# A change to a kernel

A Trainium2 kernel in Tile for eight cores. Each change is traced through the code before it is run; then its result is given, and at the end why.

## The inputs

From the reference program:

~~~python
kernel_name = 'mk_decoder_preln_d1_seqx_r8_41138e'
~~~

The reference program's inputs, by name, type and shape, before any split over the cores:

~~~text
x: bfloat16 [32, 64, 512]
ctx_1024: bfloat16 [32, 64, 128]
mask_SxS2_ff0: bfloat16 [64, 64]
L0_attn_in_proj_w: bfloat16 [18560, 512]
L0_attn_conv_w: bfloat16 [10240, 1, 4]
L0_attn_conv_b: bfloat16 [10240]
L0_attn_dt_bias: bfloat16 [128]
L0_attn_A_log: bfloat16 [128]
L0_attn_D: bfloat16 [128]
L0_attn_norm_w: bfloat16 [8192]
L0_attn_out_w: bfloat16 [512, 8192]
L0_ffn_A: bfloat16 [4, 16, 512]
L0_ffn_B: bfloat16 [4, 512, 16]
L0_ffn_Wr: bfloat16 [4, 512]
~~~

## The kernel

This version passes the check below. Parts that the changes do not touch are left out, as marked.

~~~python
import concourse.bass as bass
from concourse import mybir
from concourse.masks import make_identity
AF = mybir.ActivationFunctionType
ALU = mybir.AluOpType
AX = mybir.AxisListType
BF = mybir.dt.bfloat16
F32 = mybir.dt.float32
CORES = ("core_a", "core_b", "hbm")
GROUPS = [list(range(8))]
EPS = 1e-5
def input_shard_spec():
    return {
        "x": (CORES, None, None),
        "ctx_1024": (CORES, None, None),
        "L0_attn_dt_bias": (CORES,),
        "L0_attn_A_log": (CORES,),
        "L0_attn_D": (CORES,),
        "L0_attn_norm_w": (CORES,),
        "L0_attn_out_w": (None, CORES),
    }
def kernel(tc, ins, outs):
# ... lines 23 to 28 left out
    V, S, G, T = nc.vector, nc.scalar, nc.gpsimd, nc.tensor
    from contextlib import ExitStack
    with ExitStack() as es:
        cst = es.enter_context(tc.sbuf_pool(name="cst", bufs=1))
        wk = es.enter_context(tc.sbuf_pool(name="wk", bufs=2))
# ... lines 34 to 37 left out
        def psA(shape, dt=F32, name="psA"):
            return pp.tile(shape, dt, tag="A", bufs=2, name=name)
        def psS(shape, dt=F32, name="psS"):
            return pp.tile(shape, dt, tag="S", bufs=2, name=name)
        x_raw = cst.tile([128, 2, 512], BF, name="x_raw")
# ... lines 43 to 45 left out
        w_raw = raw.tile([128, 18, 512], BF, name="w_raw")
        wdt_raw = raw.tile([16, 512], BF, name="wdt_raw")
        cw = cst.tile([128, 10, 4], BF, name="cw")
        cbBC = cst.tile([128, 2], BF, name="cbBC")
# ... lines 50 to 60 left out
        cbx = cst.tile([128, 8, 64], BF, name="cbx")
        V.memset(cbx[:], 0.0)
        dtb = cst.tile([128, 16], BF, name="dtb")
        alog = cst.tile([128, 16], BF, name="alog")
        dsk = cst.tile([128, 8], BF, name="dsk")
# ... lines 66 to 69 left out
        nw = cst.tile([128, 8], BF, name="nw")
        cbT = cst.tile([128, 8], BF, name="cbT")
        ctxr = cst.tile([128, 4, 128], BF, name="ctxr")
        msk = cst.tile([128, 64], BF, name="msk")
        fa = cst.tile([68, 512], BF, name="fa")
        fb = cst.tile([128, 4, 4, 16], BF, name="fb")
        ident = cst.tile([128, 128], BF, name="ident")
        make_identity(nc, ident[:])
        mhalf = cst.tile([128, 1], F32, name="mhalf")
        pmh = cst.tile([128, 2], F32, name="pmh")
# ... lines 80 to 82 left out
        trig = cst.tile([128, 128], BF, name="trig")
# ... lines 84 to 86 left out
        tri = cst.tile([128, 64], BF, name="tri")
# ... lines 88 to 91 left out
        onez = cst.tile([128, 64], BF, name="onez")
# ... lines 93 to 95 left out
        XP, BP = [], []
        for b in range(2):
            t_ = cst.tile([128, 8, 8, 67], BF, name=f"xp{b}")
            G.memset(t_[:, :, :, 0:3], 0.0)
            XP.append(t_)
            t2 = cst.tile([128, 2, 8, 67], BF, name=f"bp{b}")
# ... lines 102 to 104 left out
        Aneg = cst.tile([128, 16], F32, name="Aneg")
        dum = cst.tile([128, 1], F32, name="dum")
        def ln_stats(src, n=128, st=None):
            mv = wk.tile([n, 2], F32, tag="ln_mv", name="ln_mv")
            rs = wk.tile([n, 1], F32, tag="ln_rs", name="ln_rs")
            if st is None:
                st = wk.tile([n, 6], F32, tag="ln_st", name="ln_st")
                V.bn_stats(st[:], src)
            V.bn_aggr(mv[:], st[:])
            V.tensor_scalar(rs[:], mv[:, 1:2], EPS, None, op0=ALU.add)
            G.tensor_tensor(rs[:], rs[:], mhalf[0:n, :], op=ALU.pow)
            return mv, rs
        def ln_apply(src, dst, mv, rs):
            V.tensor_scalar(dst, src, mv[:, 0:1], rs[:, 0:1], op0=ALU.subtract, op1=ALU.mult)
        xn = raw.tile([128, 2, 512], BF, name="xn")
        snd = [raw.tile([128, 2, 4, 64], BF, name=f"snd{q}") for q in range(2)]
        xT = [cst.tile([128, 8, 4, 64], BF, name=f"xT{q}") for q in range(4)]
# ... lines 122 to 124 left out
        WT = cst.tile([128, 4, 18, 128], BF, name="WT")
        WdT = cst.tile([128, 4, 16], BF, name="WdT")
        npr = [0]
        def warm0(n, w, mov):
            wt = psA([64, 512], F32, name="wt")
            for _ in range(n):
                T.matmul(wt[:], w, mov, start=True, stop=True)
        warm0(8, cbx[:, 0, :], cbx[:].rearrange("p c d -> p (c d)"))
        def wprep(c):
            tp = pp.tile([128, 4, 128], BF, tag=("S", "E")[npr[0] // 2 % 2], bufs=2, name="tp")
            for k in range(4):
                T.transpose(tp[:, k, :], w_raw[:, c, 128 * k:128 * k + 128], ident[:])
            if npr[0] % 2:
                S.copy(WT[:, :, c, :], tp[:])
            else:
                V.tensor_copy(WT[:, :, c, :], tp[:])
            npr[0] += 1
        def ln_own(pc):
            ln_apply(x_raw[:, pc, :], xn[:, pc, :], *ln_stats(x_raw[:, pc, :]))
# ... lines 144 to 168 left out
        I2 = cst.tile([128, 64], BF, name="I2")
        V.tensor_tensor(I2[:], ident[:, 0:64], ident[:, 64:128], op=ALU.add)
        I4 = cst.tile([128, 32], BF, name="I4")
# ... lines 172 to 182 left out
        dts = [cst.tile([128, 8, 2, 8], F32, name=f"dt2{pc}") for pc in range(2)]
        dAs = [cst.tile([128, 8, 16], BF, name=f"dA{pc}") for pc in range(2)]
        def dtcalc(pc):
# ... lines 186 to 193 left out
            v = wk.tile([128, 8, 16], F32, name="dtv", bufs=1)
            V.tensor_tensor(v[:], pd[:], dtb[:].unsqueeze(1).broadcast_to([128, 8, 16]), op=ALU.add)
            dt = wk.tile([128, 8, 16], F32, name="dt", bufs=1)
# ... lines 197 to 208 left out
        cwf = cst.tile([128, 2, 4], F32, name="cwf")
        V.tensor_copy(cwf[:], cw[:, 8:10, :])
        cbf = cst.tile([128, 2], F32, name="cbf")
        dgx = cst.tile([128, 4, 8, 64], BF, name="dgx")
# ... lines 213 to 215 left out
        triE = cst.tile([128, 64, 8], BF, name="triE")
        V.tensor_copy(triE[:], tri[:].unsqueeze(2).broadcast_to([128, 64, 8]))
        DI = cst.tile([128, 8, 64], BF, name="DI")
        G.tensor_tensor(DI[:], I2[:].unsqueeze(1).broadcast_to([128, 8, 64]),
                        dsk[:].unsqueeze(2).broadcast_to([128, 8, 64]), op=ALU.mult)
        OWT = cst.tile([128, 8, 4, 128], BF, name="OWT")
        nwf = cst.tile([128, 8], F32, name="nwf")
        cwx = cst.tile([128, 8, 4], F32, name="cwx")
        cbTf = cst.tile([128, 8], F32, name="cbTf")
        NOFF = 2
        UP = cst.tile([128, 2 * NOFF, 8, 64], BF, name="up")
        def owprep():
            V.tensor_copy(nwf[:], nw[:])
            V.tensor_copy(cwx[:], cw[:, 0:8, :])
            V.tensor_copy(cbTf[:], cbT[:])
            for c in range(8):
                tp = psS([128, 4, 128], BF, name="tp")
                for k in range(4):
                    T.transpose(tp[:, k, :], ow_raw[:, k, 128 * c:128 * c + 128], ident[:])
                V.tensor_scalar(OWT[:, c], tp[:], nwf[:, c:c + 1], None, op0=ALU.mult)
                yield
        bd = cst.tile([128, 4], BF, name="bd")
        msk4d = cst.tile([128, 64], BF, name="msk4d")
        kT = w_raw[:, 4:6, :].rearrange("p a (b t) -> p (a b) t", t=64)
        Kb = cst.tile([128, 16, 4, 64], BF, name="Kb")
        Vb = cst.tile([128, 32, 2, 17], BF, name="Vb")
        fAT = cst.tile([128, 4, 68], BF, name="fAT")
        fBT = cst.tile([64, 4, 128], BF, name="fBT")
        crep = w_raw[0:64, 0:4, :].rearrange("p a (b c d) -> p (a b) c d", c=4, d=16)
        nident = cst.tile([128, 128], BF, name="nident")
        ones = raw.tile([128, 128], BF, name="ones")
        nsA = cst.tile([128, 68], F32, name="nsA")
        def attn_consts():
# ... lines 249 to 272 left out
            for k in range(4):
                T.transpose(tp[:, k, :], fa[:, 128 * k:128 * k + 128], ident[0:68, 0:68])
            V.tensor_copy(fAT[:], tp[:])
            yield
            tp = psS([64, 4, 128], BF, name="tpf2")
            for k in range(4):
                T.transpose(tp[:, k, :], fb[:, k].rearrange("p e r -> p (e r)"), ident[:])
            V.tensor_scalar(fBT[:], tp[:], 2.0, None, op0=ALU.mult)
            tp = psS([128, 68], F32, name="tps")
            for k in range(4):
                T.matmul(tp[:], ones[:], fAT[:, k, :], start=(k == 0), stop=(k == 3))
            V.tensor_scalar(nsA[:], tp[:], -1.0, None, op0=ALU.mult)
            yield
        part = [prt.tile([128, 8, 512], BF, name="part0"), None]
# ... lines 287 to 290 left out
        def mkq(qi):
# ... lines 292 to 294 left out
            q.xp, q.bp, q.up = XP[qi % 2], BP[qi % 2], UP
            q.noff = NOFF if qi else 0
            q.dt = dts[q.pc][:, 4 * q.hf:4 * q.hf + 4]
            q.dA = dAs[q.pc][:, 4 * q.hf:4 * q.hf + 4]
            q.bc = wk.tile([128, 2, 512], BF, name="bc")
            q.sz = wk.tile([128, 8, 512], BF, name="sz", bufs=1)
            q.xs = wk.tile([128, 4, 1024], BF, name="xs", bufs=1)
            q.L = [None] * 4
            q.cv = [None] * 4
            q.rh = [None] * 4
            q.odd = lambda t: t > 0 if qi == 3 else t % 2 == 1
            q.py = [None] * 4
            q.ycv = ((1, 3), (1, 3), (1,), ())[qi]
            q.xac = [None] * 8
            q.g = [None] * 4
            return q
        def inproj(q, c):
            ps = psA([128, 512], F32, name="pin")
            for k in range(4):
                T.matmul(ps[:], WT[:, k, c, :], q.rhs(k), start=(k == 0), stop=(k == 3))
            return ps
        def do_bc(q, b):
            ps = inproj(q, 16 + b)
            S.copy(q.bp[:, b, :, 3:67], ps[:].rearrange("p (s t) -> p s t", t=64))
        def bcconv(q):
            q.ac = [wk.tile([128, 8, 64], F32, name="bcac", bufs=2) for _ in range(2)]
            for b in range(2):
                ac = q.ac[b]
                V.tensor_scalar(ac[:], q.bp[:, b, :, 0:64], cwf[:, b, 0:1], None, op0=ALU.mult)
                yield
                for k in range(1, 4):
                    V.scalar_tensor_tensor(ac[:], q.bp[:, b, :, k:k + 64], cwf[:, b, k:k + 1], ac[:], op0=ALU.mult, op1=ALU.add)
                    yield
        def do_bcsilu(q):
            for b in range(2):
                S.activation(q.bc[:, b, :], q.ac[b][:].rearrange("p s t -> p (s t)"), AF.Silu, bias=cbf[:, b:b + 1])
        def do_x(q, c, v=False):
            ps = inproj(q, 8 + c)
            (V.tensor_copy if v else S.copy)(q.xp[:, c, :, 3:67], ps[:].rearrange("p (s t) -> p s t", t=64))
            if c % 4 < q.noff:
                ac = wk.tile([128, 8, 64], F32, name="xac", bufs=4)
                S.activation(ac[:], ps[:].rearrange("p (s t) -> p s t", t=64), AF.Identity, bias=cbTf[:, c:c + 1], scale=cwx[:, c, 3:4])
                q.xac[c] = ac
        def xconv(q, c, ks):
            for k in ks:
                dst = q.up[:, 2 * (c % 4) + c // 4] if k == 2 else q.xac[c][:]
                V.scalar_tensor_tensor(dst, q.xp[:, c, :, k:k + 64], cwx[:, c, k:k + 1], q.xac[c][:], op0=ALU.mult, op1=ALU.add)
                yield
        def do_z(q, c):
            ps = inproj(q, c)
            S.activation(q.sz[:, c, :], ps[:], AF.Silu)
        def do_rh(q, t):
            rh = wk.tile([128, 2, 64, 8], BF, name="rh", bufs=4)
            V.tensor_tensor(rh[:], triE[:].unsqueeze(1).broadcast_to([128, 2, 64, 8]), q.dA[:, t].rearrange("p (a h) -> p a h", a=2).unsqueeze(2).broadcast_to([128, 2, 64, 8]), op=ALU.mult)
            q.rh[t] = rh
        def do_e(q, t):
            rh = q.rh[t]
            L = wk.tile([128, 2, 8, 64], BF, name="L", bufs=6)
            pe = [pp.tile([128, 64, 8], F32, tag=(f"cv{s}" if t == 0 else "E" if t == 2 else "S"), bufs=(2 if t else 1), name="pe") for s in range(2)]
            for hh in range(2):
                for s in range(2):
                    sl = slice(64 * s, 64 * s + 64)
                    T.matmul(pe[s][64 * hh:64 * hh + 64], trig[sl, sl], rh[sl, hh], start=True, stop=True, skip_group_check=True)
            for s in range(2):
                S.activation(L[:, s], pe[s][:].rearrange("p i h -> p h i"), AF.Exp)
            q.L[t] = L
        def do_ldt(q, t):
            L = q.L[t]
            G.tensor_tensor(L[:], L[:], q.dt[:, t].unsqueeze(3).broadcast_to([128, 2, 8, 64]), op=ALU.mult)
        def do_cb(q, t):
            pcb = psS([128, 2, 64], F32, name="pcb")
            for s in range(2):
                o_ = t * 128 + s * 64
                for hh in range(2):
                    T.matmul(pcb[64 * hh:64 * hh + 64, s, :], q.bc[:, 0, o_:o_ + 64], q.bc[:, 1, o_:o_ + 64], start=True, stop=True, skip_group_check=True)
            cbm = wk.tile([128, 2, 64], BF, name="cbm")
            V.tensor_tensor(cbm[:], pcb[:], tri[:].unsqueeze(1).broadcast_to([128, 2, 64]), op=ALU.mult)
            L = q.L[t]
            V.tensor_tensor(L[:], L[:], cbm[:].unsqueeze(2).broadcast_to([128, 2, 8, 64]), op=ALU.mult)
            V.tensor_tensor(L[:], L[:], DI[:].unsqueeze(1).broadcast_to([128, 2, 8, 64]), op=ALU.add)
        def do_conv(q, t, s):
            if s == 0:
                q.cv[t] = [pp.tile([128, 512], F32, tag=(f"cv{r}" if q.odd(t) else "E"), bufs=(1 if q.odd(t) else 2), name=f"cv{r}") for r in range(2)]
                for c, s_ in [(c, s_) for s_ in range(2) for c in range(q.noff)]:
                    for r in range(2):
                        for hh in range(2):
                            o_ = 256 * s_ + 64 * c
                            T.matmul(q.cv[t][r][64 * hh:64 * hh + 64, o_:o_ + 64], q.up[64 * r:64 * r + 64, 2 * c + hh, 2 * t + s_, :],
                                     I2[64 * r:64 * r + 64, :], start=True, stop=True, skip_group_check=True)
                for hh in range(2):
                    for r in range(2):
                        T.matmul(q.cv[t][r][64 * hh:64 * hh + 64, :].rearrange("p (s c d) -> p s c d", s=2, d=64)[:, :, q.noff:], onez[64 * r:64 * r + 64, :],
                                 cbx[64 * r:64 * r + 64, 4 * hh + q.noff:4 * hh + 4, :].unsqueeze(1).broadcast_to([64, 2, 4 - q.noff, 64]),
                                 start=True, stop=False, skip_group_check=True)
            pc_ = q.cv[t]
            for c in range(q.noff, 4):
                for k in range(4):
                    for r in range(2):
                        for hh in range(2):
                            o_ = 256 * s + 64 * c
                            T.matmul(pc_[r][64 * hh:64 * hh + 64, o_:o_ + 64],
                                     q.xp[64 * r:64 * r + 64, 4 * hh + c, 2 * t + s, k:k + 64],
                                     dgx[64 * r:64 * r + 64, k, 4 * hh + c, :], start=False, stop=(k == 3), skip_group_check=True)
            if s == 1:
                for r in range(2):
                    S.activation(q.xs[:, t].rearrange("p (c r d) -> p r c d", r=2, d=64)[:, r],
                                 pc_[r][:].rearrange("p (c d) -> p c d", d=64), AF.Silu)
        def do_y(q, t, gate=True):
            cvt = t in q.ycv
            py = q.py[t] = [pp.tile([128, 4, 128], F32, tag=(f"cv{hh}" if cvt else "E"), bufs=(1 if cvt else 2), name="py") for hh in range(2)]
            L = q.L[t]
            for s in range(2):
                for c in range(4):
                    for hh in range(2):
                        for r in range(2):
                            sl = slice(64 * hh, 64 * hh + 64)
                            o_ = ((s * 4 + c) * 2 + r) * 64
                            T.matmul(py[hh][64 * r:64 * r + 64, c, 64 * s:64 * s + 64], q.xs[sl, t, o_:o_ + 64], L[sl, s, 2 * c + r, :],
                                     start=True, stop=True, skip_group_check=True)
            if gate:
                do_g(q, t)
        def do_g(q, t):
            py = q.py[t]
            g = wk.tile([128, 8, 128], BF, name="g")
            o_ = t * 128
            for hh in range(2):
                V.tensor_tensor(g[:, 4 * hh:4 * hh + 4, :], py[hh][:], q.sz[:, 4 * hh:4 * hh + 4, o_:o_ + 128], op=ALU.mult)
            q.g[t] = g
        def out_gen(q, t, pgt="S"):
            g = q.g[t]
            pg = pp.tile([128, 32], F32, tag=pgt, bufs=(1 if pgt == "cv0" else 2), name="pg")
            for c in range(8):
                for j in range(4):
                    T.matmul(pg[32 * j:32 * j + 32, :], g[:, c, 32 * j:32 * j + 32], g[:, c, 32 * j:32 * j + 32],
                             start=(c == 0), stop=(c == 7), tile_position=(0, 32 * j), skip_group_check=True)
            dsc = wk.tile([128, 32], BF, name="dsc")
            ss = wk.tile([128, 1], F32, name="ss")
            V.scalar_tensor_tensor(dsc[:], pg[:], 1.0, I4[:], op0=ALU.mult, op1=ALU.mult, accum_out=ss[:])
            V.tensor_scalar(ss[:], ss[:], 1.0 / 1024, EPS, op0=ALU.mult, op1=ALU.add)
            G.tensor_tensor(ss[:], ss[:], mhalf[:], op=ALU.pow)
            yield
            sp = q.pc == 1 and q.hf == 1 and t == 3
            po = [psA([128, 512], F32, name="po")]
            if sp:
                po.append(psS([128, 256], F32, name="po"))
            for h in range(len(po)):
                for c in range(8):
                    if sp:
                        T.matmul(po[h][:, 0:256], g[:, c, :], OWT[:, c].rearrange("p k m -> p (k m)")[:, 256 * h:256 * h + 256], start=(c == 0), stop=(c == 7))
                    else:
                        T.matmul(po[h][:], g[:, c, :], OWT[:, c].rearrange("p k m -> p (k m)"), start=(c == 0), stop=(c == 7))
                    if c == 3 and h == 0:
                        yield
            if q.pc == 0 or q.hf == 0:
                for a in range(2):
                    S.activation(part[q.pc][64 * q.hf:64 * q.hf + 64, 2 * t + a, :], po[0][64 * a:64 * a + 64, :], AF.Copy, scale=ss[64 * a:64 * a + 64, 0:1])
            else:
                for h in range(2):
                    for a in range(2):
                        src = po[h][64 * a:64 * a + 64, 0:256] if sp else po[0][64 * a:64 * a + 64, 256 * h:256 * h + 256]
                        S.activation(partA[0][64 * h:64 * h + 64, 2 * t + a, :], src, AF.Copy, scale=ss[64 * a:64 * a + 64, 0:1])
            yield
        def do_out(q, t):
            for _ in out_gen(q, t, "cv0" if t == 0 and q.ycv else "S"):
                pass
        reds = [None, None]
        def rscat(pc, sl=slice(0, 128)):
            if reds[pc] is None:
                reds[pc] = wk.tile([128, 512], BF, name="red", bufs=2)
            red = reds[pc][sl]
            src = part[pc][sl]
            with tc.collective(replica_groups=GROUPS, shared_outs=[red], shared_ins=[src], sems=1) as cc:
                inc = cc.remote_dma_broadcast_einops(red, src, remote_sem=cc.sems[0],
                                                     reduce="R p S c -> S p c", op=ALU.add)
                cc.wait_inc(cc.sems[0], inc, acquire=[red], acquire_for_writing=[src])
        WARM = [7, 4, 2]
        def warm(n):
            if n:
                wt = psS([128, 512], F32, name="wt")
            for _ in range(n):
                T.matmul(wt[:], ident[:], OWT[:, 0].rearrange("p k m -> p (k m)"), start=True, stop=True)
        def tail(pc, last):
            red = reds[pc]
            x1 = wk.tile([128, 512], F32, name="x1", bufs=1)
            if not last:
                V.tensor_tensor(x1[:], red[:], x_raw[:, pc, :], op=ALU.add)
            else:
                px = [pp.tile([128, 256], F32, tag="E", bufs=2, name="px") for _ in range(2)]
                for h in range(2):
                    cs = slice(256 * h, 256 * h + 256)
                    T.matmul(px[h][:], ident[:], x_raw[:, 1, cs], start=True, stop=False, skip_group_check=True)
                    T.matmul(px[h][0:64], ident[0:64, 0:64], red[0:64, cs], start=False, stop=True, skip_group_check=True)
                warm(WARM[0])
                for R in range(8):
                    for h in range(2):
                        hl = slice(64 * h, 64 * h + 64)
                        T.matmul(px[h][64:128], ident[hl, hl], recv[0][hl, R, :], start=False, stop=(R == 7), skip_group_check=True)
                warm(WARM[1])
            qn = wk.tile([128, 512], BF, name="qn", bufs=1)
            scl = wk.tile([128, 2], F32, name="scl", bufs=1)
            if not last:
                st = ln_stats(x1[:])
                ln_apply(x1[:], qn[:], *st)
            else:
                st = wk.tile([128, 2, 6], F32, name="st1", bufs=1)
                mv = wk.tile([128, 2], F32, tag="ln_mv", name="ln_mv")
# ... lines 501 to 503 left out
                for h in range(2):
                    V.tensor_scalar(qn[:, 256 * h:256 * h + 256], px[h][:], mv[:, 0:1], None, op0=ALU.subtract)
                V.tensor_scalar(scl[:], mv[:, 1:2].broadcast_to([128, 2]), EPS, None, op0=ALU.add)
                for h in range(2):
                    S.copy(x1[:, 256 * h:256 * h + 256], px[h][:])
                G.tensor_tensor(scl[:], scl[:], pmh[:], op=ALU.pow)
                istd = wk.tile([128, 128], BF, name="istd", bufs=1)
            x2 = wk.tile([128, 512], F32, name="x2", bufs=1)
            x2b = wk.tile([128, 512], BF, name="x2b", bufs=1)
            st2 = wk.tile([128, 2, 6], F32, name="st2", bufs=1)
            t72 = wk.tile([128, 72], F32, name="t72", bufs=1)
            V.memset(t72[:, 68:72], -1e30)
            yield
            tq = psS([128, 4, 128], BF, name="tq")
            for k in range(4):
                T.transpose(tq[:, k, :], qn[:, 128 * k:128 * k + 128], ident[:])
            qT = wk.tile([128, 4, 128], BF, name="qT", bufs=1)
            V.tensor_copy(qT[:], tq[:])
            if last:
                V.tensor_scalar(istd[:], ident[:], scl[:, 1:2], None, op0=ALU.mult)
                V.tensor_scalar(scl[:, 0:1], scl[:, 0:1], 0.25, None, op0=ALU.mult)
            yield
            scp, prs, pTs, pv = [None] * 4, [None] * 4, [None] * 4, [None] * 2
            def sc(ct):
                tags, nb = (("S", "S"), 2) if not last or ct == 2 else (("E", "E"), 2) if ct == 1 else (("cv0", "cv1"), 1)
                ps = [pp.tile([128, 4, 64], F32, tag=tags[r], bufs=nb, name=f"sc{r}") for r in range(2)]
                def msk_mm(start, stop):
                    for r in range(2):
                        T.matmul(ps[r][:], (istd if last else ident)[:], msk4d[:].unsqueeze(1).broadcast_to([128, 4, 64]), start=start, stop=stop, skip_group_check=True)
                if not last:
                    msk_mm(True, False)
                for s in range(2):
                    for r in range(2):
                        sl = slice(64 * s, 64 * s + 64)
                        T.matmul(ps[r][sl], qT[64 * r:64 * r + 64, ct, sl], Kb[64 * r:64 * r + 64, (2 * pc + s) * 4 + ct], start=last, stop=not last, skip_group_check=True)
                if last:
                    msk_mm(False, False)
                mx = wk.tile([128, 8], BF, name="mx")
                for r in range(2):
                    V.tensor_reduce(mx[:, 4 * r:4 * r + 4], ps[r][:], axis=AX.X, op=ALU.max)
                if not last:
                    sb = wk.tile([128, 8, 64], F32, name="sb", bufs=1)
                    for r in range(2):
                        V.tensor_tensor(sb[:, 4 * r:4 * r + 4], ps[r][:], mx[:, 4 * r:4 * r + 4].unsqueeze(2).broadcast_to([128, 4, 64]), op=ALU.subtract)
                    pr = wk.tile([128, 512], BF, name="pr")
                    S.activation(pr[:], sb[:].rearrange("p h t -> p (h t)"), AF.Exp, scale=0.25)
                    prs[ct] = pr
                scp[ct] = (ps, mx)
            def sub(ct):
                if not last:
                    return
                ps, mx = scp[ct]
                pr = wk.tile([128, 512], BF, name="pr")
                for r in range(2):
                    T.matmul(ps[r][:], nident[:], mx[:, 4 * r:4 * r + 4].unsqueeze(2).broadcast_to([128, 4, 64]), start=False, stop=True, skip_group_check=True)
                for r in range(2):
                    S.activation(pr[:, 256 * r:256 * r + 256], ps[r][:].rearrange("p h t -> p (h t)"), AF.Exp, scale=scl[:, 0:1])
                prs[ct] = pr
            def tr(ct):
                tpp = psA([128, 4, 128], BF, name="tpp")
                for j in range(4):
                    T.transpose(tpp[:, j, :], prs[ct][:, 128 * j:128 * j + 128], ident[:])
                pT = wk.tile([128, 4, 128], BF, name="pT")
                (S.copy if last and ct >= 2 else V.tensor_copy)(pT[:], tpp[:])
                pTs[ct] = pT
            def av(ct):
                if ct % 2 == 0:
                    pv[ct // 2] = pp.tile([128, 16, 17], F32, tag="E", bufs=2, name="pv") if last else pp.tile([128, 16, 17], F32, tag="cv1", bufs=1, name="pv")
                for j in range(4):
                    hp = (ct % 2) * 4 + j
                    gidx = 2 * ct + j // 2
                    for s in range(2):
                        T.matmul(pv[ct // 2][64 * s:64 * s + 64, 2 * hp:2 * hp + 2, :], pTs[ct][:, j, 64 * s:64 * s + 64],
                                 Vb[:, (2 * pc + s) * 8 + gidx], start=True, stop=True, skip_group_check=True)
            rcs, obs = [None] * 2, [None] * 2
            def n1(b):
                rc = wk.tile([128, 16], F32, name="rc")
                V.reciprocal(rc[:], pv[b][:, :, 16])
                ob = wk.tile([128, 16, 16], F32, name="ob", bufs=2)
                V.tensor_tensor(ob[:], pv[b][:, :, 0:16], rc[:].unsqueeze(2).broadcast_to([128, 16, 16]), op=ALU.mult)
                obs[b] = ob
            def n2(b):
                hs_ = slice(256 * b, 256 * b + 256)
                V.tensor_tensor(x2b[:, hs_], obs[b][:].rearrange("p h d -> p (h d)"), x1[:, hs_], op=ALU.add)
                V.bn_stats(st2[:, b, :], x2b[:, hs_])
            def n4(b):
                hs_ = slice(256 * b, 256 * b + 256)
                V.tensor_tensor(x2[:, hs_], obs[b][:].rearrange("p h d -> p (h d)"), x1[:, hs_], op=ALU.add)
            fT = wk.tile([128, 4, 128], BF, name="fT", bufs=1)
            def n3(b):
                tq = (psA if last else psS)([128, 2, 128], BF, name="tqf")
                for k in range(2):
                    o_ = 128 * (2 * b + k)
                    T.transpose(tq[:, k, :], x2b[:, o_:o_ + 128], ident[:])
                (S.copy if last else V.tensor_copy)(fT[:, 2 * b:2 * b + 2, :], tq[:])
            seq = ([[(sc, 0)], [(sc, 1)], [(sub, 0)], [(sc, 2)], [(sub, 1)], [(tr, 0)], [(sub, 2)], [(sc, 3)], [(tr, 1)], [(av, 0)],
                    [(sub, 3)], [(tr, 2)], [(av, 1)], [(tr, 3), (n1, 0)], [(n2, 0), (av, 2)], [(n3, 0), (av, 3)], [(n1, 1), (n2, 1)]] if last else
                   [[(sc, 0)], [(sc, 1)], [(tr, 0)], [(av, 0), (sc, 2)], [(tr, 1)], [(av, 1), (n1, 0)], [(sc, 3)], [(tr, 2), (n2, 0)],
                    [(av, 2), (tr, 3), (n4, 0)], [(av, 3), (n1, 1), (n3, 0), (n2, 1)]])
            for i, st_ in enumerate(seq):
                if i:
                    yield
                for f_, ct in st_:
                    f_(ct)
            mv = wk.tile([128, 2], F32, tag="ln_mv", name="mv2")
            V.bn_aggr(mv[:], st2[:])
            rs = wk.tile([128, 1], F32, tag="ln_rs", name="rs2")
            V.tensor_scalar(rs[:], mv[:, 1:2], EPS, None, op0=ALU.add)
            G.tensor_tensor(rs[:], rs[:], mhalf[:], op=ALU.pow)
            yield
            n3(1)
            yield
            pm = psS([128, 68], F32, name="pm")
            for k in range(4):
                T.matmul(pm[:], fT[:, k, :], fAT[:, k, :], start=(k == 0), stop=(k == 3))
            V.scalar_tensor_tensor(t72[:, 0:68], nsA[:], mv[:, 0:1], pm[:], op0=ALU.mult, op1=ALU.add)
            lg = t72[:, 64:68]
            m8 = wk.tile([128, 8], F32, name="m8")
            V.max(m8[:], t72[:, 64:72])
            hr = wk.tile([128, 1], F32, name="hr")
            V.tensor_scalar(hr[:], rs[:], -0.5, None, op0=ALU.mult)
            hs = wk.tile([128, 1], F32, name="hs")
            V.tensor_scalar(hs[:], m8[:, 0:1], m8[:, 1:2], hr[:, 0:1], op0=ALU.add, op1=ALU.mult)
            th = wk.tile([128, 4], F32, name="th")
            S.activation(th[:], lg, AF.Tanh, bias=hs[:, 0:1], scale=rs[:, 0:1])
            sel = wk.tile([128, 4], F32, name="sel")
            V.tensor_scalar(sel[:], lg, m8[:, 1:2], rs[:, 0:1], op0=ALU.is_ge, op1=ALU.mult)
            if last:
                n4(0)
            V.scalar_tensor_tensor(th[:], th[:], 1.0, sel[:], op0=ALU.add, op1=ALU.mult)
            mg = wk.tile([128, 4, 16], BF, name="mg")
            V.tensor_tensor(mg[:], t72[:, 0:64].rearrange("p (e r) -> p e r", r=16), th[:].unsqueeze(2).broadcast_to([128, 4, 16]), op=ALU.mult)
            n4(1)
            yield
            tm = psS([64, 128], BF, name="tm")
            T.transpose(tm[:], mg[:].rearrange("p e r -> p (e r)"), ident[:])
            mT = wk.tile([64, 128], BF, name="mT")
            V.tensor_copy(mT[:], tm[:])
            yield
            pdl = psS([128, 512], F32, name="pdl")
            T.matmul(pdl[:], mT[:], fBT[:].rearrange("p k m -> p (k m)"), start=True, stop=True)
            o4 = out[:, :, :].rearrange("(r q s) t c -> q (s t) r c", q=2, s=2)
            nh = 2 if last else 1
            sl = [slice(512 // nh * h, 512 // nh * (h + 1)) for h in range(nh)]
            x3 = [wk.tile([128, 512 // nh], BF, name=f"x3{pc}{h}", bufs=1) for h in range(nh)]
            for h in range(nh):
                V.tensor_tensor(x3[h][:], pdl[:, sl[h]], x2[:, sl[h]], op=ALU.add)
            with tc.collective(replica_groups=GROUPS, shared_outs=[ev[pc][:, :, sl[h]] for h in range(nh)], sems=nh) as cc:
                inc = [cc.remote_dma_broadcast_einops(ev[pc][:, :, sl[h]], x3[h][:], remote_sem=cc.sems[h], repeat="R p c -> S p R c") for h in range(nh)]
                for h in range(nh):
                    cc.wait_inc(cc.sems[h], inc[h], acquire=[ev[pc][:, :, sl[h]]])
            for h in range(nh):
                (nc.sync if h == 0 else nc.scalar).dma_start(out=o4[pc][:, :, sl[h]], in_=ev[pc][:, :, sl[h]])
        def step_all(gen):
            for _ in gen:
                pass
        def step(gen, n=1):
            for _ in range(n):
                if gen is not None:
                    next(gen, None)
        XSL = ((0, 0), (0, 1), (1, 0), (2, 0), (3, 0))
        def phase_b(q, qn, side=None, tl=None):
            bg = qn.bg = bcconv(qn)
            xo = [1, 5, 0, 4, 2, 3, 6, 7]
            def dv():
                for ks in ((0, 1), (2,)):
                    for c in xo[0:4]:
                        yield from xconv(qn, c, ks)
            qn.dv = dv()
            for t in range(4):
                for s in range(2):
                    do_conv(q, t, s)
                    do_z(q, 2 * t + s)
                    if t == 0 and s == 1:
                        do_bcsilu(q)
                    step(side)
                    if t > 1 and (t, s) != (3, 1):
                        step(bg)
                    if t == 1 or t == 2:
                        do_cb(q, 2 * t + s - 2)
                    if t in (0, 1) and s == 1:
                        do_bc(qn, t)
                    if (t, s) in XSL:
                        do_x(qn, xo[XSL.index((t, s))])
                    if t >= 2:
                        do_rh(qn, 2 * t + s - 4)
                    step(qn.dv, (0, 1, 2, 1, 1, 1, 1, 0)[2 * t + s])
                    step(tl)
            S.activation(dum[:], mhalf[:], AF.Exp)
            do_x(qn, xo[5])
            do_e(qn, 0)
            do_ldt(qn, 0)
            step(side)
            do_y(q, 0)
            do_x(qn, xo[6], v=True)
            do_e(qn, 1)
            do_ldt(qn, 1)
            step(side)
            do_y(q, 1)
            step(qn.dv, 2)
            do_x(qn, xo[7])
            do_e(qn, 2)
            step(side)
            step(qn.dv)
            do_e(qn, 3)
            step(tl)
        def phase_a(q, qn, mid=None):
            do_out(q, 0)
            do_ldt(qn, 2)
            step(mid)
            do_y(q, 2)
            do_out(q, 1)
            do_ldt(qn, 3)
            step(qn.dv, 1)
            step(qn.bg, 1)
            step(mid)
            do_y(q, 3)
            S.activation(dum[:], mhalf[:], AF.Silu)
            do_out(q, 2)
            step(qn.dv, 1)
            step(qn.bg, 1)
            do_out(q, 3)
            step(qn.bg, 9)
            step(mid)
        q0 = mkq(0)
        do_bc(q0, 0)
        do_bc(q0, 1)
        wprep(10)
        wprep(11)
# ... lines 733 to 742 left out
        V.tensor_copy(cbf[:], cbBC[:])
        bg = bcconv(q0)
        for c in range(8):
            do_x(q0, c, v=(c == 0))
            step(bg)
            if c % 2 == 0:
                do_rh(q0, c // 2)
            if c < 4:
                wprep(12 + c)
            else:
                wprep(2 * c - 8)
                wprep(2 * c - 7)
            if c % 2 == 1:
                do_e(q0, c // 2)
                do_ldt(q0, c // 2)
            if c == 4:
                nc.sync.dma_start(out=ow_raw, in_=ins["L0_attn_out_w"][:, :].rearrange("(c p) k -> p c k", p=128))
            if c == 5:
                send_own(1)
        step(bg, 9)
        q1 = mkq(1)
        ow = owprep()
        phase_b(q0, q1, side=ow)
        step(ow, 9)
        phase_a(q0, q1, mid=dtcalc(1))
        rscat(0, slice(0, 64))
        q2 = mkq(2)
        ac = attn_consts()
        phase_b(q1, q2, side=ac)
        step(ac, 9)
        raw_es.close()
        late = es.enter_context(tc.sbuf_pool(name="late", bufs=1, reuse_waits="tile"))
        part[1] = late.tile([128, 8, 512], BF, name="part1")
        partA[0] = late.tile([128, 8, 256], BF, name="partA")
        recv[0] = late.tile([128, 8, 256], BF, name="recv")
        for i in range(2):
            ev[i] = part[0] if i == 0 else late.tile([128, 8, 512], BF, name="ev1")
        phase_a(q1, q2)
        rscat(0, slice(64, 128))
        q3 = mkq(3)
        tg = tail(0, False)
        def tg_pre():
            for _ in range(4):
                yield
            next(tg)
            yield
            yield
            next(tg)
            yield
        phase_b(q2, q3, tl=tg_pre())
        og = [out_gen(q2, t, "cv0") for t in range(4)]
        sched = [(og[0], 1), (tg, 1), (og[0], 1), (tg, 1), (og[0], 1), (tg, 1), 2, (og[1], 1), (tg, 1), (og[1], 1), (tg, 1), (og[1], 1), (tg, 1), 3,
                 (og[2], 1), (tg, 1), (og[2], 1), (tg, 1), (og[2], 1), (tg, 1), (og[3], 2), (tg, 1), (og[3], 1), (tg, 1)]
        for it in sched:
            if isinstance(it, int):
                do_ldt(q3, it)
                do_y(q2, it)
                step(q3.dv, 1)
                step(q3.bg, 1)
                if it == 3:
                    S.activation(dum[:], mhalf[:], AF.Silu)
            else:
                step(*it)
        step(q3.bg, 9)
        rscat(1, slice(0, 64))
        do_conv(q3, 0, 0)
        do_z(q3, 0)
        do_conv(q3, 0, 1)
        do_z(q3, 1)
        do_bcsilu(q3)
        step(tg)
        do_conv(q3, 1, 0)
        do_z(q3, 2)
        step(tg)
        do_conv(q3, 1, 1)
        do_z(q3, 3)
        do_cb(q3, 0)
        step(tg)
        do_conv(q3, 2, 0)
        do_cb(q3, 1)
        do_z(q3, 4)
        step(tg)
        do_conv(q3, 2, 1)
        do_z(q3, 5)
        step(tg)
        do_cb(q3, 2)
        do_conv(q3, 3, 0)
        do_z(q3, 6)
        step(tg)
        do_y(q3, 0, gate=False)
        do_z(q3, 7)
        do_g(q3, 0)
        do_conv(q3, 3, 1)
        do_cb(q3, 3)
        do_y(q3, 1)
        do_out(q3, 0)
        do_y(q3, 2)
        do_out(q3, 1)
        do_y(q3, 3)
        do_out(q3, 2)
        do_out(q3, 3)
        with tc.collective(replica_groups=GROUPS, shared_outs=[recv[0][:]], sems=1) as cc:
            inc = cc.remote_dma_broadcast_einops(recv[0][:], partA[0][:], remote_sem=cc.sems[0], rearrange="R p S c -> S p R c")
            cc.wait_inc(cc.sems[0], inc, acquire=[recv[0][:]])
        step(tg, 30)
        for _ in tail(1, True):
            pass
~~~

## The check

Each version is built for the chip and then run in the instruction-level simulator with its race detector on. The run must end, and the outputs must be finite and agree with the reference within bounds. A version can fail by a data race, a semaphore race, a deadlock, NaN or inf, wrong values, a read of memory that it has not written, or a refusal by the build. The simulator fills memory that was never written with NaN and refuses most reads of bytes that still belong to an earlier tile. Tile gives a tile its slot at its first write; tiles of one tag take their slots in the order in which the code first writes them, while other ready work may be reordered; a deadlock over slots is found when the kernel is built.

## Change 1, to the kernel above

~~~diff
--- before.py
+++ after.py
@@ -524,34 +524,42 @@
                 V.tensor_scalar(scl[:, 0:1], scl[:, 0:1], 0.25, None, op0=ALU.mult)
             yield
             scp, prs, pTs, pv = [None] * 4, [None] * 4, [None] * 4, [None] * 2
+            def sc_one(ct):
+                ps = psS([128, 8, 64], name="sc")
+                T.matmul(ps[:], ident[:], msk4d[:].unsqueeze(1).broadcast_to([128, 8, 64]), start=True, stop=False, skip_group_check=True)
+                for s in range(2):
+                    for r in range(2):
+                        sl = slice(64 * s, 64 * s + 64)
+                        T.matmul(ps[sl, 4 * r:4 * r + 4], qT[64 * r:64 * r + 64, ct, sl], Kb[64 * r:64 * r + 64, (2 * pc + s) * 4 + ct], start=False, stop=False, skip_group_check=True)
+                mx = wk.tile([128, 8], BF, name="mx")
+                V.tensor_reduce(mx[:], ps[:], axis=AX.X, op=ALU.max)
+                scp[ct] = (ps, mx)
+            def sub_one(ct):
+                ps, mx = scp[ct]
+                T.matmul(ps[:], nident[:], mx[:].unsqueeze(2).broadcast_to([128, 8, 64]), start=False, stop=True, skip_group_check=True)
+                pr = wk.tile([128, 512], BF, name="pr")
+                S.activation(pr[:], ps[:].rearrange("p h t -> p (h t)"), AF.Exp, scale=0.25)
+                prs[ct] = pr
             def sc(ct):
+                if not last:
+                    return sc_one(ct)
                 tags, nb = (("S", "S"), 2) if not last or ct == 2 else (("E", "E"), 2) if ct == 1 else (("cv0", "cv1"), 1)
                 ps = [pp.tile([128, 4, 64], F32, tag=tags[r], bufs=nb, name=f"sc{r}") for r in range(2)]
                 def msk_mm(start, stop):
                     for r in range(2):
-                        T.matmul(ps[r][:], (istd if last else ident)[:], msk4d[:].unsqueeze(1).broadcast_to([128, 4, 64]), start=start, stop=stop, skip_group_check=True)
-                if not last:
-                    msk_mm(True, False)
+                        T.matmul(ps[r][:], istd[:], msk4d[:].unsqueeze(1).broadcast_to([128, 4, 64]), start=start, stop=stop, skip_group_check=True)
                 for s in range(2):
                     for r in range(2):
                         sl = slice(64 * s, 64 * s + 64)
-                        T.matmul(ps[r][sl], qT[64 * r:64 * r + 64, ct, sl], Kb[64 * r:64 * r + 64, (2 * pc + s) * 4 + ct], start=last, stop=not last, skip_group_check=True)
-                if last:
-                    msk_mm(False, False)
+                        T.matmul(ps[r][sl], qT[64 * r:64 * r + 64, ct, sl], Kb[64 * r:64 * r + 64, (2 * pc + s) * 4 + ct], start=True, stop=False, skip_group_check=True)
+                msk_mm(False, False)
                 mx = wk.tile([128, 8], BF, name="mx")
                 for r in range(2):
                     V.tensor_reduce(mx[:, 4 * r:4 * r + 4], ps[r][:], axis=AX.X, op=ALU.max)
-                if not last:
-                    sb = wk.tile([128, 8, 64], F32, name="sb", bufs=1)
-                    for r in range(2):
-                        V.tensor_tensor(sb[:, 4 * r:4 * r + 4], ps[r][:], mx[:, 4 * r:4 * r + 4].unsqueeze(2).broadcast_to([128, 4, 64]), op=ALU.subtract)
-                    pr = wk.tile([128, 512], BF, name="pr")
-                    S.activation(pr[:], sb[:].rearrange("p h t -> p (h t)"), AF.Exp, scale=0.25)
-                    prs[ct] = pr
                 scp[ct] = (ps, mx)
             def sub(ct):
                 if not last:
-                    return
+                    return sub_one(ct)
                 ps, mx = scp[ct]
                 pr = wk.tile([128, 512], BF, name="pr")
                 for r in range(2):
@@ -564,7 +572,7 @@
                 for j in range(4):
                     T.transpose(tpp[:, j, :], prs[ct][:, 128 * j:128 * j + 128], ident[:])
                 pT = wk.tile([128, 4, 128], BF, name="pT")
-                (S.copy if last and ct >= 2 else V.tensor_copy)(pT[:], tpp[:])
+                (S.copy if not last or ct >= 2 else V.tensor_copy)(pT[:], tpp[:])
                 pTs[ct] = pT
             def av(ct):
                 if ct % 2 == 0:
@@ -598,8 +606,8 @@
                 (S.copy if last else V.tensor_copy)(fT[:, 2 * b:2 * b + 2, :], tq[:])
             seq = ([[(sc, 0)], [(sc, 1)], [(sub, 0)], [(sc, 2)], [(sub, 1)], [(tr, 0)], [(sub, 2)], [(sc, 3)], [(tr, 1)], [(av, 0)],
                     [(sub, 3)], [(tr, 2)], [(av, 1)], [(tr, 3), (n1, 0)], [(n2, 0), (av, 2)], [(n3, 0), (av, 3)], [(n1, 1), (n2, 1)]] if last else
-                   [[(sc, 0)], [(sc, 1)], [(tr, 0)], [(av, 0), (sc, 2)], [(tr, 1)], [(av, 1), (n1, 0)], [(sc, 3)], [(tr, 2), (n2, 0)],
-                    [(av, 2), (tr, 3), (n4, 0)], [(av, 3), (n1, 1), (n3, 0), (n2, 1)]])
+                   [[(sc, 0)], [(sub, 0), (sc, 1)], [(tr, 0)], [(sub, 1), (sc, 2)], [(av, 0), (tr, 1)], [(av, 1), (n1, 0), (sub, 2), (sc, 3)],
+                    [(tr, 2), (n2, 0)], [(sub, 3), (av, 2), (n4, 0)], [(tr, 3), (n3, 0)], [(av, 3), (n1, 1), (n2, 1)]])
             for i, st_ in enumerate(seq):
                 if i:
                     yield
@@ -661,7 +669,7 @@
             for _ in range(n):
                 if gen is not None:
                     next(gen, None)
-        XSL = ((0, 0), (0, 1), (1, 0), (2, 0), (3, 0))
+        XSL = (0, 2, 4, 5, 6)
         def phase_b(q, qn, side=None, tl=None):
             bg = qn.bg = bcconv(qn)
             xo = [1, 5, 0, 4, 2, 3, 6, 7]
@@ -670,25 +678,24 @@
                     for c in xo[0:4]:
                         yield from xconv(qn, c, ks)
             qn.dv = dv()
-            for t in range(4):
-                for s in range(2):
-                    do_conv(q, t, s)
-                    do_z(q, 2 * t + s)
-                    if t == 0 and s == 1:
-                        do_bcsilu(q)
-                    step(side)
-                    if t > 1 and (t, s) != (3, 1):
-                        step(bg)
-                    if t == 1 or t == 2:
-                        do_cb(q, 2 * t + s - 2)
-                    if t in (0, 1) and s == 1:
-                        do_bc(qn, t)
-                    if (t, s) in XSL:
-                        do_x(qn, xo[XSL.index((t, s))])
-                    if t >= 2:
-                        do_rh(qn, 2 * t + s - 4)
-                    step(qn.dv, (0, 1, 2, 1, 1, 1, 1, 0)[2 * t + s])
-                    step(tl)
+            for h in range(8):
+                t, s = h // 2, h % 2
+                do_conv(q, t, s)
+                do_z(q, h)
+                if h == 0:
+                    do_bcsilu(q)
+                step(side)
+                step(bg, (0, 0, 0, 1, 1, 2, 2, 0)[h])
+                if 1 <= h <= 4:
+                    do_cb(q, h - 1)
+                if h in (1, 3):
+                    do_bc(qn, h // 2)
+                if h in XSL:
+                    do_x(qn, xo[XSL.index(h)])
+                if 3 <= h <= 6:
+                    do_rh(qn, h - 3)
+                step(qn.dv, (0, 1, 1, 1, 1, 1, 1, 1)[h])
+                step(tl)
             S.activation(dum[:], mhalf[:], AF.Exp)
             do_x(qn, xo[5])
             do_e(qn, 0)
@@ -699,9 +706,9 @@
             do_e(qn, 1)
             do_ldt(qn, 1)
             step(side)
+            do_x(qn, xo[7])
             do_y(q, 1)
             step(qn.dv, 2)
-            do_x(qn, xo[7])
             do_e(qn, 2)
             step(side)
             step(qn.dv)
@@ -791,18 +798,18 @@
             yield
         phase_b(q2, q3, tl=tg_pre())
         og = [out_gen(q2, t, "cv0") for t in range(4)]
-        sched = [(og[0], 1), (tg, 1), (og[0], 1), (tg, 1), (og[0], 1), (tg, 1), 2, (og[1], 1), (tg, 1), (og[1], 1), (tg, 1), (og[1], 1), (tg, 1), 3,
-                 (og[2], 1), (tg, 1), (og[2], 1), (tg, 1), (og[2], 1), (tg, 1), (og[3], 2), (tg, 1), (og[3], 1), (tg, 1)]
+        sched = [0, 0, 0, "t", "Y2", 1, "t", 1, "t", 1, "t", "Y3", 2, "t", 2, "t", 2, "t", 3, "t", 3, "t", 3, "t"]
         for it in sched:
-            if isinstance(it, int):
-                do_ldt(q3, it)
-                do_y(q2, it)
+            if it == "t":
+                step(tg)
+            elif it in ("Y2", "Y3"):
+                do_ldt(q3, int(it[1]))
+                do_y(q2, int(it[1]))
                 step(q3.dv, 1)
                 step(q3.bg, 1)
-                if it == 3:
-                    S.activation(dum[:], mhalf[:], AF.Silu)
             else:
-                step(*it)
+                step(og[it])
+        S.activation(dum[:], mhalf[:], AF.Silu)
         step(q3.bg, 9)
         rscat(1, slice(0, 64))
         do_conv(q3, 0, 0)
~~~

### Trace

1. The diff, in order.
   - `sc_one`/`sub_one`: new for `tail(0, False)`. One `[128, 8, 64]` F32 tile, tag S, replaces two `[128, 4, 64]` tiles. Subtraction of the max moves from VectorE (`sb`) to a matmul with `nident`.
   - `sc`: dispatches to `sc_one`; the rest serves `last` only. `sub` dispatches to `sub_one`.
   - `tr`: copy on ScalarE when not last.
   - `seq` for not last: ten entries, reordered.
   - `XSL` and the `phase_b` loop: indexed by `h`; silu, `do_cb`, `do_rh`, `do_x`, `bg`, `dv` at new places.
   - `do_x(qn, xo[7])` moves before `do_y(q, 1)`.
   - `sched`: new order, Silu preload after the loop.

2. Shapes of `sc_one`. `psS([128, 8, 64], name="sc")` takes dt F32: 512 values, 2 KiB, one whole bank. The mask matmul streams 8*64 = 512 columns, the limit. The K product writes `ps[sl, 4 * r:4 * r + 4]`, [64, 4, 64], from stationary `qT[64r.., ct, sl]` and moving `Kb[64r.., idx]`, [64, 4, 64]. All agree.

3. Accumulation bits. The mask matmul has `start=True` over the whole tile, so it clears and sets every column in all four quadrants. The K products and the later `nident` product have `start=False` and add. The `tensor_reduce` between them does not change the bits. The sum is mask + score − max, and Exp with scale 0.25 matches the old formula. Values close.

4. Which array rows do the K products use? First trips: s=0, r=0 contracts partitions 0-63 and writes PSUM partitions 0-63, columns 0-255. Next, s=0, r=1 contracts partitions 64-127 and writes PSUM partitions 0-63, columns 256-511. Then s=1, r=0 and s=1, r=1 do the same on partitions 64-127. So neighbours on the tensor queue sit at row tiles 0 and 64 and target the same bank and the same quadrants. The old form had `ps[r]`, a bank per row tile.

5. Does anything keep those two apart? Both are TensorE instructions, with no instruction between them and no data dependency, as the columns are disjoint. The Trainium skill (PSUM) says that different row tiles cannot access one PSUM bank at the same time, that software must keep them apart, and that two such writes of one tiling mode into one bank × quadrant raise a collision at four or more fp32 columns per matmul. Here each writes 256. The Trainium skill (TensorE) says that matmuls in distinct row groups run concurrently, starting about 4 ns apart; in-order start and end is therefore no protection. Tile gives two TensorE instructions queue order only, which is not enough across row tiles. Disjoint columns do not help. The suspicion stands.

6. Is this shape avoided elsewhere? `do_conv` writes `q.cv[t][r]` per row tile r, `do_e` writes `pe[s]` per s, `do_y` writes `py[hh]` per hh. In the last tail, `px[h][64:128]` takes only row tile h, and `px[h][0:64]` lies in other quadrants with full-height `warm` matmuls between. `out_gen` and `av` contract all 128 rows. The new score tile alone mixes row tiles in one bank and quadrant.

7. Slots of tag S while a score tile waits. `sched` has ten "t", matching ten entries of `seq`. Scores: t1 `sc0`; t2 `sub0, sc1`; t4 `sub1, sc2`; t6 `sub2, sc3`; t8 `sub3`; t9 `n3(0)` takes S. Each `sub` precedes the next `sc`. Between them `out_gen` uses cv0 and A, `do_y(q2, 2)` and `do_y(q2, 3)` use E as q2's `ycv` is `(1,)`. `do_e`, which needs two S tiles, is finished inside `phase_b`; `tg_pre` reaches only `tq` there, at h=6. No slot cycle.

8. Tag A: `po` is held across one yield, for instance og[1] from its second to third step with `tr(0)` between: two slots, two tiles. `pv[0]` on cv1 is released by `n1(0)` at t6 before `av(2)` at t8. `pr`, `mx` and `pT`, two buffers each, never have more than two live. No deadlock there.

9. `phase_b` loop. `do_bcsilu(q)` at h=0 needs `q.ac`, completed by `step(bg, 9)` earlier; the new `bcac` tiles are first written at h=3, after that read was issued. `do_cb(q, 0)` at h=1 follows the silu. `bg` steps: one at h=3 (b=0, after `do_bc(qn, 0)` at h=1), two by h=4, four by h=5, six by h=6; b=1 starts at the fifth, after `do_bc(qn, 1)` at h=3. This closes.

10. `dv` steps: h=1,2 take c=1 (`do_x` at h=0); h=3,4 take c=5 (h=2); h=5,6 take c=0 (h=4); h=7 takes c=4, k=0 (h=5). Seven in all, as before (0+1+2+1+1+1+1+0 = 7). The eighth and ninth follow `do_y(q, 1)`; the ninth is the first with k=2, writing `UP`, after every `do_conv(q)`. `cwx` is written by `step(side)` at h=0, ahead of `do_x`. `do_rh(qn, 0..3)` runs at h=3..6, before `do_e`.

11. Remaining items. `do_x(qn, xo[7])` uses tag A, whose tiles are copied out at once. After ten "t", the six later `step(tg)` calls cover `n3(1)`, `pm`, `tm` and `pdl`. The writer of `nident` lies in left-out lines, possibly in `attn_consts`; nothing rests on it. SBUF use falls by `sb`.

12. Weighing. Slots, generator counts and values close, so the build has no visible cause to refuse. The certain fault is in step 5: for each of the four `ct`, adjacent matmuls from row tiles 0 and 64 write one bank × quadrant with nothing between them. The forecast is a PSUM bank conflict reported as a race in `sc_one(0)`.

Verdict before the run: it fails with a data race (chance of passing: 9 in 100).

### Result

The version failed with a data race.

~~~text
concourse.bass_interp.WorkerRaceCondition: Worker process crashed during simulation: 1 (exit code 1), 2 (exit code 1), 3 (exit code 1), 4 (exit code 1), 5 (exit code 1), 6 (exit code 1), 7 (exit code 1), 8 (exit code 1)
Worker 1 raised bass_rust.PsumBankConflict: PSUM bank conflict (core 0): PE WRITE(sc_3579) and the earlier PE WRITE(sc_3579) both use PSUM bank 2, partitions 0-31, and nothing orders them: the earlier instruction is PE instruction #5076 and engine PE is only synchronized with PE instructions through #4990. PSUM collision: two Tensor Engine matmuls from different row tiles (stationary operands at SBUF partitions 0 and 64, tiling mode 64x64) write the same PSUM bank quadrant (partitions 0-63 and 0-63) without ordering. The PE array runs different row tiles of one tiling mode concurrently; on trn [cut]
Prior Instruction I-3581 :  PE Matmult out=[dt.float32@sc_3579_set:[[512, 64], [1, 256]]] in=[dt.bfloat16@Kb_296_set:[[4096, 64], [1, 256]], dt.bfloat16@qT_3352_set:[[512, 64], [1, 64]]] start_tensor_calc=False stop_tensor_calc=False tile_size=(64, 64) tile_position=(0, 0) ldweights=False  layer=timed_kernel
Current Instruction I-3582 :  PE Matmult out=[dt.float32@sc_3579_set+256:[[512, 64], [1, 256]]] in=[dt.bfloat16@Kb_296_set+262144:[[4096, 64], [1, 256]], dt.bfloat16@qT_3352_set+32768:[[512, 64], [1, 64]]] start_tensor_calc=False stop_tensor_calc=False tile_size=(64, 64) tile_position=(64, 0) ldweights=False  layer=timed_kernel
Prior Instruction Traceback:
File "kernel.py", line 804, in kernel
step(tg)
File "kernel.py", line 671, in step
next(gen, None)
File "kernel.py", line 615, in tail
f_(ct)
File "kernel.py", line 545, in sc
return sc_one(ct)
~~~

## Trying a fix

Steps 4 and 5 found this fault. I-3581 and I-3582 are the `sc_one` K products for r=0 and r=1, at `tile_position` (0, 0) and (64, 0), both in `sc_3579`, bank 2. The repair gives each r its own bank; the matmul subtraction stays.

~~~diff
--- before.py
+++ after.py
@@ -526,18 +526,22 @@
             scp, prs, pTs, pv = [None] * 4, [None] * 4, [None] * 4, [None] * 2
             def sc_one(ct):
-                ps = psS([128, 8, 64], name="sc")
-                T.matmul(ps[:], ident[:], msk4d[:].unsqueeze(1).broadcast_to([128, 8, 64]), start=True, stop=False, skip_group_check=True)
+                ps = [psS([128, 4, 64], name=f"sc{r}") for r in range(2)]
+                for r in range(2):
+                    T.matmul(ps[r][:], ident[:], msk4d[:].unsqueeze(1).broadcast_to([128, 4, 64]), start=True, stop=False, skip_group_check=True)
                 for s in range(2):
                     for r in range(2):
                         sl = slice(64 * s, 64 * s + 64)
-                        T.matmul(ps[sl, 4 * r:4 * r + 4], qT[64 * r:64 * r + 64, ct, sl], Kb[64 * r:64 * r + 64, (2 * pc + s) * 4 + ct], start=False, stop=False, skip_group_check=True)
+                        T.matmul(ps[r][sl], qT[64 * r:64 * r + 64, ct, sl], Kb[64 * r:64 * r + 64, (2 * pc + s) * 4 + ct], start=False, stop=False, skip_group_check=True)
                 mx = wk.tile([128, 8], BF, name="mx")
-                V.tensor_reduce(mx[:], ps[:], axis=AX.X, op=ALU.max)
+                for r in range(2):
+                    V.tensor_reduce(mx[:, 4 * r:4 * r + 4], ps[r][:], axis=AX.X, op=ALU.max)
                 scp[ct] = (ps, mx)
             def sub_one(ct):
                 ps, mx = scp[ct]
-                T.matmul(ps[:], nident[:], mx[:].unsqueeze(2).broadcast_to([128, 8, 64]), start=False, stop=True, skip_group_check=True)
+                for r in range(2):
+                    T.matmul(ps[r][:], nident[:], mx[:, 4 * r:4 * r + 4].unsqueeze(2).broadcast_to([128, 4, 64]), start=False, stop=True, skip_group_check=True)
                 pr = wk.tile([128, 512], BF, name="pr")
-                S.activation(pr[:], ps[:].rearrange("p h t -> p (h t)"), AF.Exp, scale=0.25)
+                for r in range(2):
+                    S.activation(pr[:, 256 * r:256 * r + 256], ps[r][:].rearrange("p h t -> p (h t)"), AF.Exp, scale=0.25)
                 prs[ct] = pr
             def sc(ct):
~~~

Row tiles 0 and 64 now write separate banks, so the reported pair is gone. The new risk is tag S: each score pair holds both slots until its `sub`. In `seq` every `sub` comes before the next `sc`, `sub` 3 comes before `n3(0)`, and the interleaved `out_gen` and `do_y` calls use cv0, A and E. No slot cycle is visible. A fault in the reordered `phase_b`, hidden until now, is the smaller remaining risk. Chance of passing: 88 in 100.

The patched version passed the check.

The run confirms that a bank per row tile removes the reported conflict, that the `seq` of change 1 builds with both S slots held by a score pair, and that outputs agree; the patched version was not run on a chip. It cures the fault. It gives up the single `[128, 8, 64]` score tile, with its one mask matmul, one `tensor_reduce` and one Exp per `ct`. The printed code shows no other place to mend.

## Why change 1 failed

The deciding rule comes from the Trainium skill (PSUM): different row tiles of one tiling mode may not write one bank × quadrant at the same time, and software must order them. Before the change, `ps[r]` in `sc` gave each row tile its own bank. A chip would be harmed: the skill reports error 1004 measured at four or more fp32 columns per matmul.

The trace in hindsight. The forecast was right. Step 5 decided it, with step 4 giving the row tiles and the column ranges, and step 12 named `sc_one(0)`.

Step 6 holds for the printed code. In the last tail, `px[1]` takes `red` from rows 0-63 into PSUM partitions 0-63 and `recv` from rows 64-127 into partitions 64-127, which are other quadrants. `do_conv` keeps one r per `cv` tile.

Step 7 counted one S tile per score. The patched version takes two, and the order that the step found, each `sub` before the next `sc`, is what lets both slots come free in time. The step also says that `do_e` needs two S tiles; that is so only for t = 1 and 3, as t = 0 uses cv0 and cv1 and t = 2 uses E. Nothing in steps 8 to 10 turns on what the patch changes.

Step 11 left the writer of `nident` open, as left-out code, but its "nothing rests on it" is false: `sub_one` now reads `nident` already in `tail(0, False)`, so the sum in step 3 needs it written by then. The patched version reads it at the same place and passes, so it is.

To carry over. When a change merges per-row-tile PSUM tiles into one bank, check whether matmuls from different row tiles of one tiling mode (here contracting partitions 0-63 and 64-127), with nothing but queue order between them, write the same 32-partition quadrant of that bank; disjoint columns and queue order do not keep them apart.
